# Two transformer layers with cross-attention, expert routing, FiLM and long convolution

A Trainium2 kernel in Tile, and a series of changes to it. Each change is traced through the code, then its result is given.

The kernel takes 8 batches of 512 tokens through a cross-attention layer with routed experts, then through a second layer of top-32 attention, FiLM, a convolution, a feed-forward block and expert-choice experts. Each stage that `emit` runs is a Python generator, and `emit` interleaves the stages of different batches by sorting their steps on planned times, which fixes the order of the instructions in the code. TensorE does matmuls and transposes into one-bank PSUM tiles, ScalarE and VectorE evacuate and normalise, GpSimd takes elementwise side work and the gathers, the two layers meet in the DRAM tensors `mid_x` and `mid_h`, and the last experts gather from the DRAM tensor `tab`. Tile derives every semaphore from tile accesses and hands out slots per tag in code order, so buffer counts and the order made by `emit` decide whether all waits can end.

## The inputs

The reference program's inputs, by name, type and shape:

~~~text
x: float32 [8, 512, 256]
ctx_768: float32 [8, 64, 192]
mask_BxS2_bk0: bool [8, 64]
mask_BxS_bf1: bool [8, 512]
mask_BxS2_bf1: bool [8, 64]
L0_xattn_W_q: float32 [256, 512]
L0_xattn_W_k: float32 [192, 512]
L0_xattn_W_v: float32 [192, 512]
L0_xattn_W_o: float32 [512, 256]
L0_xattn_b_o: float32 [256]
L0_ffn_expert_sel: float32 [16, 256]
L0_ffn_keys: float32 [16, 256, 64]
L0_ffn_values: float32 [16, 64, 256]
L0_ffn_route_scale: float32 [1]
L1_xattn_Wq: float32 [256, 128]
L1_xattn_Wk: float32 [192, 128]
L1_xattn_Wv: float32 [192, 256]
L1_xattn_W_film_in: float32 [256, 512]
L1_xattn_b_film_in: float32 [512]
L1_xattn_W_film_out: float32 [256, 512]
L1_xattn_b_film_out: float32 [512]
L1_xattn_g_norm_in: float32 [256]
L1_xattn_b_norm_in: float32 [256]
L1_xattn_g_norm_out: float32 [256]
L1_xattn_b_norm_out: float32 [256]
L1_xattn_g_ffn: float32 [256]
L1_xattn_b_ffn: float32 [256]
L1_xattn_W1: float32 [256, 1024]
L1_xattn_b1: float32 [1024]
L1_xattn_W2: float32 [1024, 256]
L1_xattn_b2: float32 [256]
L1_xattn_log_dt: float32 [256]
L1_xattn_A_re: float32 [256, 64]
L1_xattn_A_im: float32 [256, 64]
L1_xattn_C_re: float32 [256, 64]
L1_xattn_C_im: float32 [256, 64]
L1_xattn_D_skip: float32 [256]
L1_xattn_mod_gate: float32 []
L1_ffn_gate_w: float32 [8, 256]
L1_ffn_ln_gamma: float32 [256]
L1_ffn_ln_beta: float32 [256]
L1_ffn_fc1s: float32 [8, 1024, 256]
L1_ffn_b1s: float32 [8, 1024]
L1_ffn_fc2s: float32 [8, 256, 1024]
L1_ffn_b2s: float32 [8, 256]
~~~

## The kernel

This version passes the check below. Parts that the changes do not touch are left out, as marked.

~~~python
import math
from types import SimpleNamespace
from contextlib import ExitStack
import concourse.bass as bass
import concourse.tile as tile
from concourse import mybir
from concourse._compat import with_exitstack
from concourse.masks import make_identity
F32 = mybir.dt.float32
I32 = mybir.dt.int32
U8 = mybir.dt.uint8
U16 = mybir.dt.uint16
F16 = mybir.dt.float16
BF16 = mybir.dt.bfloat16
AF = mybir.ActivationFunctionType
ALU = mybir.AluOpType
AX = mybir.AxisListType
PSUM = bass.MemoryType.PSUM
DRAM = bass.MemoryType.DRAM
P = 128
B, S, D = 8, 512, 256
NT = B * S
TPB = S // P
NTILE = NT // P
SC, DC = 64, 192
H0, H1 = 8, 4
NE0, NE1 = 16, 8
FF = 1024
NF = FF // P
NSTATE = 64
KTOP0 = 4
KTOP1 = 32
CAP = NT // NE1
NQ = CAP // P
ROW = D + NE1
EPS = 1e-5
FMAX = 3.4028234663852886e38
PAD = -1e30
LISTED = 8192
TOK_SHIFT = 2048.0
IN_TIME = (0, 1, 3, 2)
SEARCH_ROUNDS = 13
BUILD_STEPS = 175
ROUND = 12582912.0
INV2PI = 1.0 / (2.0 * math.pi)
PI_A = 6.28125
PI_B = 2.0 * math.pi - PI_A
SIN_MAX = 3.1415925
# ... lines 49 to 51 left out
def xattn_ffn_two_layers(ctx: ExitStack, tc: tile.TileContext, a: dict, out: bass.AP):
    nc = tc.nc
    def pool(stack, name, bufs=1, **kw):
        return stack.enter_context(tc.tile_pool(name=name, bufs=bufs, **kw))
# ... lines 56 to 62 left out
    def ps_t(i):
        return pt[i].tile([P, 512], F32, name="ps_t")
    def ps_m(i=None):
        if i is None:
            turn[0] += 1
            i = turn[0] % 2
        return pm[i].tile([P, 512], F32, name="ps_m")
    def ps_o():
        return po.tile([P, 512], F32, name="ps_o")
    def load(p, name, src, shape, dtype=F32, eng=None):
        t = p.tile(shape, dtype, name=name)
        (eng or nc.sync).dma_start(t, src)
        return t
    def spread_row(p, name, src, eng=None):
        return load(p, name, src.partition_broadcast(P), [P, src.shape[0]], F32, eng)
    def bcast(ap, shape):
        return ap.to_broadcast(shape)
    def of_half(h):
        return slice(0, TPB) if h is None else slice(h, TPB, 2)
    def js_of(h):
        return range(TPB)[of_half(h)]
    def tiles(b, h=None):
        s = of_half(h)
        return slice(b * TPB + s.start, b * TPB + s.stop, s.step)
    xr = a["x"].rearrange("(t p) d -> p t d", p=P)
    outr = out.rearrange("(t p) d -> p t d", p=P)
    mid_x = dram.tile([NT, D], F32, name="mid_x")
    midr = mid_x.rearrange("(t p) d -> p t d", p=P)
    mid_h = dram.tile([NT, 2 * D], U16, name="mid_h")
    tab = dram.tile([NT, ROW], F32, name="tab")
    tabr = tab.rearrange("(t p) d -> p t d", p=P)
    ident = const.tile([P, P], F32, name="ident")
    make_identity(nc, ident)
    ident_h = const.tile([P, P], BF16, name="ident_h")
    nc.vector.tensor_copy(ident_h, ident)
    mhalf = const.tile([P, 1], F32, name="mhalf")
    nc.gpsimd.memset(mhalf, -0.5)
    Kf = const.tile([P, 12, D], F32, name="Kf")
    scores = const.tile([P, NTILE, NE1], F32, name="scores")
    def key_bias(p, src, name):
        m8 = p.tile([P, B * SC], U8, name=name + "_u8")
        nc.scalar.dma_start(m8, src.partition_broadcast(P))
        mb = p.tile([P, B * SC], F32, name=name)
        nc.vector.tensor_scalar(mb, m8, 1.0, FMAX, ALU.subtract, ALU.mult)
        return mb
    def inv_sqrt(dst, var):
        nc.gpsimd.tensor_scalar(dst, var, EPS, None, ALU.add)
        nc.gpsimd.tensor_tensor(dst, dst, bcast(mhalf, dst.shape), ALU.pow)
    class Norm:
        def __init__(self, name, twice=False, scale_only=False):
            self.mv = const.tile([P, NTILE, 2], F32, name="mv_" + name)
            self.rs = const.tile([P, NTILE], F32, name="rs_" + name)
            self.nm = None if scale_only else const.tile([P, NTILE], F32, name="nm_" + name)
            self.r2 = const.tile([P, NTILE], F32, name="r2_" + name) if twice else None
        def rows(self, src, t):
            st = small.tile([P, 6], F32, name="bnst")
            nc.vector.bn_stats(st, src)
            nc.vector.bn_aggr(self.mv[:, t, :], st)
        def close(self, b, h=None, shift=True):
            sl = tiles(b, h)
            inv_sqrt(self.rs[:, sl], self.mv[:, sl, 1])
            if self.nm is not None and shift:
                nc.vector.scalar_tensor_tensor(
                    self.nm[:, sl], self.mv[:, sl, 0], -1.0, self.rs[:, sl], ALU.mult, ALU.mult
                )
            if self.r2 is not None:
                r2 = self.r2[:, sl]
                nc.gpsimd.tensor_tensor(r2, self.rs[:, sl], self.rs[:, sl], ALU.mult)
                nc.gpsimd.tensor_tensor(r2, r2, self.mv[:, sl, 1], ALU.mult)
                inv_sqrt(r2, r2)
        def apply(self, dst, src, t):
            nc.scalar.activation(
                dst, src, AF.Identity, bias=self.nm[:, t : t + 1], scale=self.rs[:, t : t + 1]
            )
# ... lines 137 to 139 left out
    def transposed(i, dst, rows, evict=None):
        n = len(rows) * P
        for k in range(D // P):
            ps = ps_t((i + k) % 2 if i > 1 else i)
            for j, r in enumerate(rows):
                nc.tensor.transpose(ps[:, j * P : (j + 1) * P], r[:, k * P : (k + 1) * P], ident)
            if evict is None:
                nc.scalar.copy(dst[:, k, :], ps[:, :n])
            else:
                evict(dst[:, k, :], ps[:, :n], k)
    def mm(ps, pairs):
        n = len(pairs)
        for i, (lhsT, rhs) in enumerate(pairs):
            nc.tensor.matmul(ps, lhsT, rhs, start=(i == 0), stop=(i == n - 1))
    center = [const.tile([P, P], F32, name="center%d" % i) for i in range(2)]
    nc.vector.tensor_scalar(center[0], ident, 1.0 / D, None, ALU.subtract)
    nc.gpsimd.memset(center[1], -1.0 / D)
    def centered(w, n):
        for c in range(0, n, 512):
            cols = slice(c, min(c + 512, n))
            pss = []
            for m in range(2):
                ps = ps_m()[:, : cols.stop - c]
                mm(ps, [(center[(k + m) % 2], w[:, k, cols]) for k in range(2)])
                pss.append(ps)
            for m in range(2):
                nc.vector.tensor_copy(w[:, m, cols], pss[m])
    def emit(parts):
        due = []
        for i, (g, n, t0, t1) in enumerate(parts):
            due += [(t0 + (t1 - t0) * (k + 0.5) / n, i) for k in range(n)]
        for _, i in sorted(due):
            next(parts[i][0], None)
        for p in parts:
            assert next(p[0], "done") == "done", p
    def two_layers(first, rhs, n=TPB):
        acc = [ps_o() for _ in range(n // 2)]
        for f in range(NF):
            h = first(f)
            yield
            for j in range(n):
                nc.tensor.matmul(
                    acc[j // 2][:, (j % 2) * D : (j % 2 + 1) * D],
                    h[:, j * P : (j + 1) * P],
                    rhs[:, f, :],
                    start=(f == 0 and j % 2 == 0),
                    stop=(f == NF - 1 and j % 2 == 1),
                )
            yield
        return [v.rearrange("p (i d) -> p i d", i=2) for v in acc]
    eb = pool(ctx, "early_b")
    kblk = eb.tile([P, B, H1, SC], F32, name="kblk")
    nc.gpsimd.memset(kblk, 0.0)
    V1T = eb.tile([P, 2, B * SC], F32, name="V1T")
# ... lines 194 to 201 left out
    def load_x(b):
        xs[b] = xa.tile([P, TPB, D], F32, name="xa")
        nc.sync.dma_start(xs[b], xr[:, tiles(b), :])
    def load_xT(b):
        xts[b] = xt.tile([P, 2, S], F32, name="xT")
        nc.sync.dma_start(xts[b], xTr[:, :, b * S : (b + 1) * S])
    cw = pool(sl, "a0_c")
    M0 = cw.tile([P, 2, B, H0, SC], F32, name="M0")
    VO = cw.tile([P, B, H0 // 2, D], F32, name="VO")
    with ExitStack() as s0:
# ... lines 212 to 229 left out
        kT = wp.tile([P, 4, B * SC], F32, name="kT")
        vT = wp.tile([P, 4, B * SC], F32, name="vT")
        sq = wp.tile([P, 4], F32, name="sq")
# ... lines 233 to 271 left out
    spread = fw.tile([3 * NE0, NF, P], BF16, name="spread")
    with ExitStack() as st:
        sp_i = pool(st, "f0_i").tile([3 * NE0, FF], I32, name="sp_i")
# ... lines 275 to 277 left out
    def conv_kernel(stack):
        kg = pool(stack, "kg")
        shp = [P, D]
        dskip = kg.tile([1, D], F32, name="dskip")
        Kt = kg.tile([P, TPB, D], F32, name="Kt")
        jv = kg.tile([P, 32], F32, name="jv")
        hv = kg.tile([P, 16], F32, name="hv")
        ph = kg.tile([P, 1], F32, name="ph")
        av = kg.tile(shp, F32, name="av")
        bv = kg.tile(shp, F32, name="bv")
        uc = kg.tile(shp, F32, name="uc")
        us = kg.tile(shp, F32, name="us")
        U = kg.tile([P, D // 2, 16], F32, name="U")
        kts = []
        def tt(o, i0, i1, op, eng=nc.vector):
            tc.keep_in_program_order(eng.tensor_tensor(o, i0, i1, op))
        def ts(o, i0, s1, s2, op0, op1=ALU.bypass, eng=nc.vector):
            tc.keep_in_program_order(eng.tensor_scalar(o, i0, s1, s2, op0, op1))
        def reduced(k, w):
            ts(k, w, INV2PI, ROUND, ALU.mult, ALU.add)
            yield
            ts(k, k, ROUND, None, ALU.subtract)
            yield
            nc.vector.scalar_tensor_tensor(w, k, -PI_A, w, ALU.mult, ALU.add)
            yield
            nc.vector.scalar_tensor_tensor(w, k, -PI_B, w, ALU.mult, ALU.add)
            yield
            ts(w, w, SIN_MAX, -SIN_MAX, ALU.min, ALU.max)
        def params():
            nc.sync.dma_start(dskip, a["D_skip"].rearrange("(o d) -> o d", o=1))
            nc.gpsimd.iota(jv, [[1, 32]], base=0, channel_multiplier=0, allow_small_or_imprecise_dtypes=True)
            nc.gpsimd.iota(hv, [[32, 16]], base=0, channel_multiplier=0, allow_small_or_imprecise_dtypes=True)
            nc.gpsimd.memset(ph[0:64], math.pi / 2)
            nc.gpsimd.memset(ph[64:128], 0.0)
            with ExitStack() as sp:
                yield from params_in(pool(sp, "kp"))
            kts.append(pool(stack, "kt"))
        def params_in(kp):
# ... lines 316 to 320 left out
            k, r, p, dt, den, t2 = (kp.tile(shp, F32, name="kp_%d" % i) for i in range(6))
            ki = kp.tile(shp, I32, name="kp_i")
# ... lines 323 to 390 left out
        def u_part(c):
# ... lines 392 to 395 left out
            def per_d(v):
                return bcast(v[:, dsl].unsqueeze(2), shape)
            hb = bcast(hv.unsqueeze(1), shape)
            e = kts[0].tile(shape, F32, name="k_e")
            w = kts[0].tile(shape, F32, name="k_w")
            cs = kts[0].tile(shape, F32, name="k_c")
# ... lines 402 to 406 left out
            yield from reduced(kts[0].tile(shape, F32, name="k_k"), w)
# ... lines 408 to 422 left out
        def v_part(c):
# ... lines 424 to 427 left out
            def per_d(v):
                return bcast(v[:, dsl].unsqueeze(2), shape)
            jb = bcast(jv.unsqueeze(1), shape)
            e = kts[0].tile(shape, F32, name="k_e")
            w = kts[0].tile(shape, F32, name="k_w")
# ... lines 433 to 439 left out
            yield from reduced(kts[0].tile(shape, F32, name="k_k"), w)
# ... lines 441 to 451 left out
        def transform():
            FW = []
            for j, name in enumerate(("k_e", "k_w", "k_c", "k_k")):
                FW.append(kts[0].tile([P, 1024], F32, name=name))
# ... lines 456 to 473 left out
    def attend0(b):
# ... lines 475 to 480 left out
        def weights(j):
            ps = ps_m(0)
            mm(
                ps,
                [
                    (xT[:, k, j * P : (j + 1) * P], M0[:, k, b, :, :].rearrange("p h j -> p (h j)"))
                    for k in range(2)
                ],
            )
            sc = a0t.tile([P, H0, SC], F32, name="sc", bufs=4)
            nc.vector.scalar_tensor_tensor(
                sc,
                ps.rearrange("p (h j) -> p h j", h=H0),
                n_a0.rs[:, b * TPB + j : b * TPB + j + 1],
                bcast(mb0[:, b * SC : (b + 1) * SC].unsqueeze(1), [P, H0, SC]),
                ALU.mult,
                ALU.add,
            )
            mx = small.tile([P, H0], F32, name="mx0")
            nc.vector.tensor_reduce(mx, sc, AX.X, ALU.max)
            nc.vector.tensor_tensor(sc, sc, bcast(mx.unsqueeze(2), [P, H0, SC]), ALU.subtract)
            nc.scalar.activation(sc, sc, AF.Exp)
            sm = small.tile([P, H0], F32, name="sm0")
            nc.vector.tensor_reduce(sm, sc, AX.X, ALU.add)
            nc.vector.reciprocal(sm, sm)
            nc.gpsimd.tensor_tensor(sc, sc, bcast(sm.unsqueeze(2), [P, H0, SC]), ALU.mult)
            return sc
        def values(j, sc):
# ... lines 509 to 512 left out
            eT = a0t.tile([P, 4, P], F32, name="eT")
# ... lines 514 to 519 left out
        for j in range(TPB + 2):
# ... lines 521 to 523 left out
            if j > 1:
                values(j - 2, scs.pop(j - 2))
                yield
        n_f0.close(b)
    routed = {}
    def route0(b):
        xb = xs[b]
        xT = f0t.tile([P, 2, S], F32, name="xT0")
        transposed(1, xT, [xb[:, j, :] for j in range(TPB)])
        yield
        psr = ps_m(1)
        for j in range(TPB):
            mm(
                psr[:, j * NE0 : (j + 1) * NE0],
                [(xT[:, k, j * P : (j + 1) * P], selT[:, k, :]) for k in range(2)],
            )
        NP = NE0 + 8 - KTOP0
        lg = f0t.tile([P, TPB, NP], F32, name="lg")
        nc.gpsimd.memset(lg[:, :, NE0:NP], PAD)
        rs = n_f0.rs[:, tiles(b)]
        nc.vector.tensor_tensor(
            lg[:, :, 0:NE0],
            psr[:, : TPB * NE0].rearrange("p (j e) -> p j e", j=TPB),
            bcast(rs.unsqueeze(2), [P, TPB, NE0]),
            ALU.mult,
        )
        w = f0t.tile([P, TPB, NE0], F32, name="w")
        nc.scalar.activation(w, lg[:, :, 0:NE0], AF.Exp, scale=-1.0)
        nc.vector.tensor_scalar(w, w, 1.0, None, ALU.add)
        nc.vector.reciprocal(w, w)
        m8 = f0t.tile([P, TPB, 8], F32, name="m8")
        wrk = f0t.tile([P, TPB, NP], F32, name="wrk")
        for j in range(TPB):
            nc.vector.max(m8[:, j, :], lg[:, j, :])
        nc.vector.memset(m8[:, :, KTOP0:8], PAD)
        for j in range(TPB):
            nc.vector.match_replace(wrk[:, j, :], m8[:, j, :], lg[:, j, :], 2.0 * PAD)
        sel = f0t.tile([P, TPB, NE0], F32, name="sel")
        nc.vector.tensor_tensor(sel, wrk[:, :, 0:NE0], lg[:, :, 0:NE0], ALU.not_equal)
        nc.vector.tensor_tensor(w, w, sel, ALU.mult)
        sm = small.tile([P, TPB], F32, name="sm1")
        nc.vector.tensor_reduce(sm, w, AX.X, ALU.add)
        nc.vector.tensor_scalar(sm, sm, 1e-9, None, ALU.max)
        nc.vector.reciprocal(sm, sm)
        nc.vector.scalar_tensor_tensor(sm, sm, rsc, rs, ALU.mult, ALU.mult)
        nc.vector.tensor_tensor(w, w, bcast(sm.unsqueeze(2), [P, TPB, NE0]), ALU.mult)
        w3 = f0t.tile([P, TPB, 3, NE0], BF16, name="w3")
        for i in range(3):
            nc.vector.tensor_copy(w3[:, :, i, :], w)
            if i < 2:
                nc.vector.tensor_tensor(w, w, w3[:, :, i, :], ALU.subtract)
        yield
        pw = pt[1].tile([P, 1024], BF16, name="ps_t")
        for j in range(TPB):
            nc.tensor.transpose(
                pw[: 3 * NE0, j * P : (j + 1) * P], w3[:, j].rearrange("p i e -> p (i e)"), ident_h
            )
        wT = f0t.tile([3 * NE0, S], BF16, name="wT")
        nc.scalar.copy(wT, pw[: 3 * NE0, :S])
        routed[b] = xT, wT
    def experts0(b):
        xb = xs[b]
        xT, wT = routed.pop(b)
        def first(f):
            ps = ps_m(1)
            mm(ps, [(keys[:, k, f * P : (f + 1) * P], xT[:, k, :]) for k in range(2)])
            wB = ps_m(1)
            mm(wB, [(spread[:, f, :], wT)])
            h = f0t.tile([P, S], F32, name="hT", bufs=3)
            nc.scalar.activation(h, ps, AF.Relu)
            nc.vector.tensor_tensor(h, h, wB, ALU.mult)
            return h
        for i, acc in enumerate((yield from two_layers(first, vals))):
            pair = xb[:, 2 * i : 2 * i + 2, :]
            nc.vector.tensor_tensor(pair, acc, pair, ALU.add)
            for j in (2 * i, 2 * i + 1):
                n_a1.rows(xb[:, j, :], b * TPB + j)
        n_a1.close(b)
        nc.sync.dma_start(midr[:, tiles(b), :], xb)
        x2 = xb.rearrange("p j d -> p (j d)").bitcast(U16).rearrange("p (j d i) -> p j d i", j=TPB, i=2)
        for i in range(2):
            for j in range(0, TPB, 2):
                xh = f0t.tile([P, 2, D], U16, name="xh", bufs=1)
                nc.scalar.copy(xh, x2[:, j : j + 2, :, i])
                t = b * TPB + j
                nc.sync.dma_start(
                    mid_h.rearrange("(t p) d -> p t d", p=P)[:, t : t + 2, i * D : (i + 1) * D], xh
                )
    build = conv_kernel(sl)
    def staged(b):
        load_x(b)
        yield
    def staged_T(b):
        load_xT(b)
        yield
    ns = SimpleNamespace()
    s2l, s2r = ExitStack(), ExitStack()
    def convolving():
        sl.close()
        ns.xb_p = pool(ctx, "xb", 4)
        ns.xi_p = pool(ctx, "xi", 4)
        a1c = ns.a1c = pool(s2l, "a1_c")
        ns.wq1 = load(a1c, "wq1", a["Wq1"].rearrange("(k p) n -> p k n", p=P), [P, 2, P])
# ... lines 627 to 629 left out
        ns.mb1 = key_bias(a1c, a["mask2"], "mb1")
        tm8 = load(a1c, "tm8", a["tmask"], [P, NTILE], U8)
        ns.tm = a1c.tile([P, NTILE], F32, name="tm")
        nc.vector.tensor_scalar(ns.tm, tm8, 1.0 / H1, None, ALU.mult)
        with ExitStack() as st:
            tmp = pool(st, "a1_w")
# ... lines 636 to 659 left out
    def film_weights(tmp, wname, bname, name, gb=None):
        w = load(ns.a1c, name + "_w", a[wname].rearrange("(k p) n -> p k n", p=P), [P, 2, 2 * D])
        brow = ns.a1c.tile([65, 2 * D], F32, name=name + "_b")
        nc.sync.dma_start(brow[64:65, :], a[bname].rearrange("(o d) -> o d", o=1))
        nc.vector.tensor_scalar(brow[64:65, :], brow[64:65, :], ns.gate[64:65, :], None, ALU.mult)
        nc.vector.tensor_scalar(brow[64:65, :D], brow[64:65, :D], 1.0, None, ALU.add)
        nc.vector.tensor_scalar(w, w, ns.gate, None, ALU.mult)
        if gb is not None:
            for rows, v in ((slice(0, P), w), (slice(64, 65), brow[64:65].unsqueeze(1))):
                n = rows.stop - rows.start
                s, h = v[:, :, :D], v[:, :, D:]
                g, b_ = (bcast(t[rows].unsqueeze(1), [n, v.shape[1], D]) for t in gb)
                t = tmp.tile([P, 2, D], F32, name=name + "_t")[rows, : v.shape[1]]
                nc.vector.tensor_tensor(t, s, b_, ALU.mult)
# ... lines 674 to 676 left out
    def film(which, b):
        w, brow = ns.films[which]
        ps = ps_m(0)
        mm(ps[0:SC, :], [(V1T[:, k, b * SC : (b + 1) * SC], w[:, k, :]) for k in range(2)])
        F = ns.a1t.tile([65, 2 * D], F32, name="F" + which, bufs=1)
        nc.scalar.copy(F[0:SC, :], ps[0:SC, :])
        nc.gpsimd.tensor_copy(F[64:65, :], brow[64:65, :])
        return F
    xbs, xis, ams = {}, {}, {}
    def attend1(b):
        xb = xbs[b] = ns.xb_p.tile([P, TPB, D], F32, name="xb")
        nc.sync.dma_start(xb, midr[:, tiles(b), :])
        xi = xis[b] = ns.xi_p.tile([P, TPB, D], F32, name="xi")
        uT = ns.a1t.tile([P, 2, S], F32, name="uT", bufs=1)
        u2 = uT.rearrange("p k t -> p (k t)").bitcast(U16).rearrange("p (k n i) -> p k n i", k=2, i=2)
        for k in range(D // P):
            uh = ns.a1t.tile([P, 2, S], U16, name="uh", bufs=1)
            for i in range(2):
                nc.sync.dma_start(
                    uh[:, i, :],
                    mid_h[b * S : (b + 1) * S, i * D + k * P : i * D + (k + 1) * P],
                    transpose=True,
                )
            for i in range(2):
                nc.scalar.copy(u2[:, k, :, i], uh[:, i])
        psq = ps_m(0)
        mm(psq, [(ns.wq1[:, k, :], uT[:, k, :]) for k in range(2)])
        qT = ns.a1t.tile([P, S], F32, name="qT", bufs=1)
        nc.scalar.copy(qT, psq)
        yield
        am = ns.a1t.tile([P, TPB, SC], F32, name="am", bufs=1)
        scs = []
        for j in range(TPB):
            ps = ps_m(0)
            mm(
                ps[:, : H1 * SC],
                [(qT[:, j * P : (j + 1) * P], kblk[:, b].rearrange("p h j -> p (h j)"))],
            )
            sc = ns.a1t.tile([P, H1, SC], F32, name="sc1", bufs=5)
            nc.vector.scalar_tensor_tensor(
                sc,
                ps[:, : H1 * SC].rearrange("p (h j) -> p h j", h=H1),
                n_a1.rs[:, b * TPB + j : b * TPB + j + 1],
                bcast(ns.mb1[:, b * SC : (b + 1) * SC].unsqueeze(1), [P, H1, SC]),
                ALU.mult,
                ALU.add,
            )
            scs.append(sc)
        yield
        ex = ns.a1t.tile([P, TPB, H1, SC], F32, name="ex", bufs=1)
        chosen = {}
        def weights(j):
            e = ex[:, j]
            nc.gpsimd.tensor_tensor(e, e, chosen.pop(j), ALU.mult)
            sm = small.tile([P, H1], F32, name="sm2")
            nc.vector.tensor_reduce(sm, e, AX.X, ALU.add)
            nc.vector.reciprocal(sm, sm)
            t = b * TPB + j
            nc.vector.tensor_scalar(sm, sm, ns.tm[:, t : t + 1], None, ALU.mult)
            nc.vector.tensor_scalar(am[:, j, :], e[:, 0, :], sm[:, 0:1], None, ALU.mult)
            for h in range(1, H1):
                nc.vector.scalar_tensor_tensor(
                    am[:, j, :], e[:, h, :], sm[:, h : h + 1], am[:, j, :], ALU.mult, ALU.add
                )
        for j in range(TPB):
            sc = scs[j]
            wrk = ns.a1t.tile([P, H1, SC], F32, name="wrk1", bufs=2)
            for i in range(0, KTOP1, 8):
                top = small.tile([P, H1, 8], F32, name="top")
                for h in range(H1):
                    m8 = top[:, h, :]
                    src = sc if i == 0 else wrk
                    nc.vector.max(m8, src[:, h, :])
                    nc.vector.match_replace(wrk[:, h, :], m8, src[:, h, :], -FMAX)
                if i == 0:
                    nc.gpsimd.tensor_tensor(
                        ex[:, j], sc, bcast(top[:, :, 0:1], [P, H1, SC]), ALU.subtract
                    )
                    if j == TPB - 1:
                        nc.scalar.activation(ex, ex, AF.Exp)
                elif j == TPB - 1:
                    weights(i // 8 - 1)
                yield
            chosen[j] = ns.a1t.tile([P, H1, SC], BF16, name="in1", bufs=5)
            nc.vector.tensor_tensor(chosen[j], wrk, sc, ALU.not_equal)
        weights(TPB - 1)
        yield
        Fin = film("in", b)
        pa = ps_t(0)
        for j in range(TPB):
            nc.tensor.transpose(pa[0:SC, j * P : (j + 1) * P], am[:, j, :], ident)
        amT = ams[b] = ns.a1t.tile([65, S], F32, name="amT")
        nc.scalar.copy(amT[0:SC, :], pa[0:SC, :])
        nc.gpsimd.memset(amT[64:65, :], 1.0)
        for j in range(TPB):
            t = b * TPB + j
            ps = ps_m(0)
            mm(ps, [(amT[:, j * P : (j + 1) * P], Fin)])
            v = xi[:, j, :]
            n_a1.apply(v, xb[:, j, :], t)
            nc.vector.scalar_tensor_tensor(v, v, n_a1.r2[:, t : t + 1], ps[:, :D], ALU.mult, ALU.mult)
            nc.vector.tensor_tensor(v, v, ps[:, D:], ALU.add)
    Kf8 = Kf[:, 0:8, :].rearrange("p (c f) d -> p f c d", c=2)
    KfX = Kf[:, 4:12, :].rearrange("p (c f) d -> p f c d", c=2)
    def convolve(b):
        xb, xi, amT = xbs[b], xis[b], ams.pop(b)
        Fout = film("out", b)
        fold = [ns.cvt.tile([P, 2, D], F32, name="fold%d" % i, bufs=1) for i in range(2)]
        nc.vector.tensor_tensor(fold[0], xi[:, 0:2, :], xi[:, 2:4, :], ALU.add)
        nc.gpsimd.tensor_tensor(fold[1], xi[:, 0:2, :], xi[:, 2:4, :], ALU.subtract)
        yield
        yf = [None] * 8
        for f in range(4):
# ... lines 790 to 799 left out
            for o, (kk, op) in enumerate(((Kf8, ALU.subtract), (KfX, ALU.add))):
                t = ns.cvt.tile([P, 2, D], F32, name="t%d" % o)
                nc.vector.tensor_tensor(t, xf, kk[:, f], ALU.mult)
                y = ns.cvt.tile([P, D], F32, name="yf", bufs=10)
# ... lines 804 to 806 left out
        for h in range(2):
# ... lines 808 to 811 left out
            even = ns.cvt.tile([P, D], F32, name="even")
            nc.scalar.copy(even, ps[:, :D])
            for j, op in ((h, ALU.add), (h + 2, ALU.subtract)):
                t = b * TPB + j
                yv = ns.cvt.tile([P, D], F32, name="yv")
                nc.vector.tensor_tensor(yv, even, ps[:, D:], op)
                u = ns.cvt.tile([P, D], F32, name="u")
                n_a1.apply(u, xb[:, j, :], t)
                psf = ps_m(0)
                mm(psf, [(amT[:, j * P : (j + 1) * P], Fout)])
                nc.vector.tensor_tensor(yv, yv, psf[:, :D], ALU.mult)
                nc.vector.tensor_tensor(yv, yv, psf[:, D:], ALU.add)
                nc.gpsimd.tensor_tensor(xi[:, j, :], yv, u, ALU.add)
                n_f1.rows(xi[:, j, :], t)
                yield
            if b == B - 1:
                n_f1.close(b, h)
        if b < B - 1:
            n_f1.close(b)
    def dense1(b, h=None):
        xb, xi, js = xbs[b], xis[b], js_of(h)
        n = len(js)
        hn = ns.f1t.tile([P, TPB, D], F32, name="hn", bufs=1)
        for i, j in enumerate(js):
            n_f1.apply(hn[:, i, :], xi[:, j, :], b * TPB + j)
            nc.gpsimd.tensor_tensor(xi[:, j, :], xi[:, j, :], ns.b2, ALU.add)
        def affine(dst, src, k):
            nc.scalar.activation(dst, src, AF.Identity, bias=ns.bff[:, k : k + 1], scale=ns.gff[:, k : k + 1])
        hT = ns.f1t.tile([P, 2, S], F32, name="hT1")[:, :, : n * P]
        transposed(1, hT, [hn[:, i, :] for i in range(n)], affine)
        yield
        for j in js:
            nc.gpsimd.tensor_tensor(xb[:, j, :], xb[:, j, :], ns.bout, ALU.add)
        def first(f):
            ps = ps_m(1)[:, : n * P]
            mm(ps, [(ns.w1[:, k, f * P : (f + 1) * P], hT[:, k, :]) for k in range(2)])
            g = ns.f1t.tile([P, S], F32, name="gT", bufs=3)[:, : n * P]
            nc.scalar.activation(g, ps, AF.Gelu, bias=ns.b1[:, f : f + 1])
            return g
        for i, acc in enumerate((yield from two_layers(first, ns.w2, n))):
            pair = js[2 * i : 2 * i + 2]
            rows = xi[:, pair[0] : pair[-1] + 1 : pair.step, :]
            nc.vector.tensor_tensor(rows, acc, rows, ALU.add)
            for j in pair:
                n_out.rows(xi[:, j, :], b * TPB + j)
        n_out.close(b, h, shift=h is None)
    zs = {}
    def settle(b, h=None):
        xb, xi, js = xbs[b], xis[b], js_of(h)
        if b not in zs:
            zs[b] = ns.zt_p.tile([P, TPB, D], F32, name="z")
        for j in js:
            t = b * TPB + j
            r = ns.zt_p.tile([P, D], F32, name="r_out", bufs=2)
            if h is None:
                n_out.apply(r, xi[:, j, :], t)
                nc.gpsimd.tensor_tensor(r, r, ns.gout, ALU.mult)
                nc.vector.tensor_tensor(xb[:, j, :], xb[:, j, :], r, ALU.add)
            else:
                nc.vector.scalar_tensor_tensor(
                    r, xi[:, j, :], n_out.mv[:, t, 0:1], ns.gout, ALU.subtract, ALU.mult
                )
                nc.vector.scalar_tensor_tensor(
                    xb[:, j, :], r, n_out.rs[:, t : t + 1], xb[:, j, :], ALU.mult, ALU.add
                )
            n_z.rows(xb[:, j, :], t)
            yield
        n_z.close(b, h)
        for j in js:
            n_z.apply(zs[b][:, j, :], xb[:, j, :], b * TPB + j)
    zTs, zts = {}, {}
    def offer(b, h=None):
        xb, z, js = xbs[b], zs[b], js_of(h)
        if b not in zTs:
            zTs[b] = ns.zt_p.tile([P, TPB // 2, 2, 2 * P], F32, name="zT")
            zts[b] = ns.zt_p.tile([P, TPB, ROW], F32, name="zt")
        for g in range(2) if h is None else [h]:
            transposed(1, zTs[b][:, g], [xb[:, j, :] for j in js_of(g)])
        yield
        for j in js:
            nc.gpsimd.tensor_tensor(xb[:, j, :], xb[:, j, :], z[:, j, :], ALU.add)
        zt = zts[b]
        ps = ps_m(1)
        for j in js:
            mm(
                ps[:, j * NE1 : (j + 1) * NE1],
                [(zTs[b][:, j % 2, k, j // 2 * P : (j // 2 + 1) * P], ns.gwT[:, k, :]) for k in range(2)],
            )
        lg = small.tile([P, TPB, NE1], F32, name="lg1")
        part = of_half(h)
        nc.vector.tensor_tensor(
            lg[:, part],
            ps[:, : TPB * NE1].rearrange("p (j e) -> p j e", j=TPB)[:, part],
            bcast(n_z.rs[:, tiles(b, h)].unsqueeze(2), [P, len(js), NE1]),
            ALU.mult,
        )
        nc.scalar.activation(lg[:, part], lg[:, part], AF.Tanh)
        sc = scores[:, b * TPB : (b + 1) * TPB, :]
        for i, j, n, di in {None: ((0, 0, 2, 1), (2, 3, 1, 1), (3, 2, 1, 1)), 0: ((0, 0, 2, 3),), 1: ((1, 1, 2, 1),)}[h]:
            dj = 1 if h is None else 2
            to, fr = slice(i, i + (n - 1) * di + 1, di), slice(j, j + (n - 1) * dj + 1, dj)
            nc.vector.tensor_scalar(sc[:, to, :], lg[:, fr, :], 1.0, 0.5, ALU.add, ALU.mult)
            nc.gpsimd.tensor_copy(zt[:, fr, D:], sc[:, to, :])
        for j in js:
            t = b * TPB + j
            nc.scalar.activation(zt[:, j, :D], z[:, j, :], AF.Identity, scale=n_z.r2[:, t : t + 1])
        sl = tiles(b, h)
        nc.sync.dma_start(outr[:, sl, :], xb[:, part])
        nc.sync.dma_start(tabr[:, sl, :], zt[:, part])
    def once(action):
        action()
        yield
    def fc_weights(e):
        f1 = ns.wpool.tile([P, 2, FF], F32, name="fc1")
        nc.sync.dma_start(f1, a["fc1T"][e].rearrange("(k p) n -> p k n", p=P))
        f2 = ns.wpool.tile([P, NF, D], F32, name="fc2")
        nc.sync.dma_start(f2, a["fc2T"][e].rearrange("(c p) n -> p c n", p=P))
        return f1, f2
    def transposed_scores(h):
        pst = ps_t(0)
        nc.tensor.transpose(
            pst[:, :P], scores.rearrange("p t e -> p (t e)")[:, h * P : (h + 1) * P], ident
        )
        nc.vector.tensor_copy(ns.sT[:, h * P : (h + 1) * P], pst[:, :P])
    def constants(p):
        def iota(name, shape, dtype, pattern, base=0, mul=0):
            t = p.tile(shape, dtype, name=name)
            nc.gpsimd.iota(
                t, pattern, base=base, channel_multiplier=mul, allow_small_or_imprecise_dtypes=True
            )
            return t
        ns.iota_s = iota("iota_s", [P, P, NTILE], F16, [[1, P], [0, NTILE]])
        ns.qi = iota("qi", [P, NQ], F32, [[1, NQ]], base=LISTED // P)
        ns.tok = p.tile([P, NTILE], F32, name="tok")
        tok4 = ns.tok.rearrange("p (b i) -> p b i", i=TPB)
        for i, j in enumerate(IN_TIME):
            nc.gpsimd.iota(
                tok4[:, :, i],
                [[S, B]],
                base=j * P - int(TOK_SHIFT),
                channel_multiplier=1,
                allow_small_or_imprecise_dtypes=True,
            )
        ns.ones_h = p.tile([P, P], F16, name="ones_h")
        nc.gpsimd.memset(ns.ones_h, 1.0)
        ns.behind = []
        for i, sign in enumerate((1, -1)):
            t = p.tile([P, P], F16, name="behind%d" % i)
            nc.gpsimd.memset(t, -1.0)
            nc.gpsimd.affine_select(
                out=t, in_=t, compare_op=ALU.is_gt, fill=0.0, base=0,
                pattern=[[-sign, P]], channel_multiplier=sign,
            )
            nc.vector.scalar_tensor_tensor(t, ident, float(LISTED), t, ALU.mult, ALU.add)
            ns.behind.append(t)
        same_i = iota("same_i", [P, P], I32, [[1, P]], base=P, mul=-1)
        nc.vector.tensor_scalar(same_i, same_i, NE1 - 1, None, ALU.bitwise_and)
        ns.same = p.tile([P, P], F16, name="same")
        nc.vector.tensor_scalar(ns.same, same_i, 0.0, None, ALU.is_equal)
        third = iota("third", [P, 3], F32, [[1, 3]], base=1)
        ns.step = p.tile([P, SEARCH_ROUNDS, 3], F32, name="step")
        for r in range(SEARCH_ROUNDS):
            nc.vector.tensor_scalar(ns.step[:, r, :], third, 2.0 ** (-1 - 2 * r), None, ALU.mult)
        ns.seg = p.tile([P, NE1, 2 * NTILE], F32, name="seg")
        nc.gpsimd.memset(ns.seg, 1.0)
        nc.gpsimd.memset(ns.seg[:, :, 0:1], 0.0)
    def ending():
        s2l.close()
        last = ns.last = pool(ctx, "last")
        ns.gam = load(last, "gam", a["gamma"], [P, 2])
        ns.bet = load(last, "bet", a["beta"], [P, 2])
        ns.bb1 = load(last, "bb1", a["b1s"], [P, NE1 * NF])
        ns.bb2 = last.tile([P, NE1, D], F32, name="bb2")
        nc.sync.dma_start(ns.bb2.rearrange("p e d -> p (e d)"), a["b2s"].partition_broadcast(P))
        ns.wpool = pool(ctx, "fc_w", 2)
        ns.fcs = {e: fc_weights(e) for e in range(2)}
        constants(last)
        ns.sT = last.tile([P, 2 * P], F32, name="sT")
        rehearsal = last.tile([P, D], F32, name="rehearsal")
        none = last.tile([P, 1], I32, name="none")
        nc.gpsimd.memset(none, 0)
        for _ in range(2):
            nc.gpsimd.indirect_dma_start(
                out=rehearsal,
                out_offset=None,
                in_=mid_x[:, :],
                in_offset=bass.IndirectOffsetOnAxis(ap=none, axis=0),
            )
        transposed_scores(0)
    T2 = 8.0
    parts = [(build, BUILD_STEPS, 0.8, 7.4)]
# ... lines 1003 to 1013 left out
    for b in range(B):
        t = T2 + b
        parts += [(attend1(b), 20, t + 0.05, t + 1), (convolve(b), 12, t + 1.2, t + 2.2)]
        if b < B - 1:
            parts += [
                (dense1(b), 18, t + 2.25, t + 3.25),
                (settle(b), 5, t + 3.3, t + 3.45),
                (offer(b), 2, t + 3.7, t + 3.9) if b < B - 2 else (offer(b), 2, t + 3.5, t + 3.6),
            ]
        else:
            for h in range(2):
                u = t + 2.0 + 0.5 * h
                parts += [
                    (dense1(b, h), 18, u, u + 0.55),
                    (settle(b, h), 3, u + 0.65, u + 0.7),
                    (offer(b, h), 2, u + 0.75, u + 0.8),
                ]
    parts.append((once(ending), 1, T2 + B + 1.3, T2 + B + 1.3))
    emit(parts)
    s2r.close()
    transposed_scores(1)
    sT, last = ns.sT, ns.last
    thr = last.tile([P, 1], F32, name="thr")
    nc.vector.memset(thr, 0.0)
    for r in range(SEARCH_ROUNDS):
        cnt = small.tile([P, 3], F16, name="cnt")
        for i in range(3):
            ge = small.tile([P, 2 * P], F16, name="ge")
            nc.vector.scalar_tensor_tensor(
                ge,
                sT,
                thr,
                bcast(ns.step[:, r, i : i + 1], [P, 2 * P]),
                ALU.subtract,
                ALU.is_ge,
                accum_out=cnt[:, i : i + 1],
            )
        pso = ps_o()
        mm(pso[:, :3], [(ns.same, cnt)])
        ok = small.tile([P, 3], F32, name="ok")
        taken = small.tile([P, 1], F32, name="taken")
        nc.vector.tensor_scalar(ok, pso[:, :3], CAP - 0.5, None, ALU.is_ge, ALU.add, accum_out=taken)
        nc.vector.scalar_tensor_tensor(thr, taken, 2.0 ** (-1 - 2 * r), thr, ALU.mult, ALU.add)
    pst = ps_t(1)
    nc.tensor.transpose(pst[:, :P], bcast(thr, [P, P]), ident)
    shp = [P, NE1, NTILE]
    slot = last.tile(shp, F16, name="slot")
    part = last.tile([P, 2, NE1, NTILE], I32, name="part")
    with ExitStack() as s7:
        sp = pool(s7, "sel_p")
        cat = sp.tile([P, NE1, 2, NTILE], F16, name="cat")
        by_e = scores.rearrange("p t e -> p e t")
        tbb = bcast(pst[:, :NE1].unsqueeze(2), shp)
        nc.vector.tensor_tensor(cat[:, :, 0, :], by_e, tbb, ALU.is_gt)
        nc.vector.tensor_tensor(cat[:, :, 1, :], by_e, tbb, ALU.is_equal)
# ... lines 1069 to 1076 left out
        run = sp.tile([P, NE1, 2, NTILE], F32, name="run")
# ... lines 1078 to 1082 left out
        pos = sp.tile(shp, I32, name="pos")
# ... lines 1084 to 1086 left out
        nc.vector.tensor_copy(slot, part[:, 0])
    wk2 = pool(ctx, "x_t", 2)
    yp = pool(ctx, "x_y", 3 * NQ)
    def listed(e):
        shape = [P, NTILE, NQ]
        tokq = wk2.tile(shape, F16, name="tokq")
        pin = tc.keep_in_program_order
        ins = nc.vector.tensor_tensor(
            tokq, bcast(part[:, 1, e, :].unsqueeze(2), shape), bcast(ns.qi.unsqueeze(1), shape), ALU.is_equal
        )
        pin(ins)
        pin(nc.vector.tensor_tensor(tokq, tokq, bcast(ns.tok.unsqueeze(2), shape), ALU.mult))
        pso = ps_o()
        n = NTILE // 2
        for g in range(2):
            ts = slice(g * n, (g + 1) * n)
            hot = wk2.tile([P, P, n], F16, name="hot%d" % g)
            ins = nc.vector.tensor_tensor(
                hot,
                ns.iota_s[:, :, ts],
                bcast(slot[:, e, ts].unsqueeze(1), [P, P, n]),
                ALU.is_equal,
            )
            pin(ins)
            for t in range(g * n, (g + 1) * n):
                nc.tensor.matmul(
                    pso[:, :NQ], hot[:, :, t - g * n], tokq[:, t, :], start=(t == 0), stop=(t == NTILE - 1)
                )
        idx = wk2.tile([P, NQ], I32, name="idx", bufs=3)
        nc.vector.tensor_scalar(idx, pso[:, :NQ], TOK_SHIFT, None, ALU.add)
        ys = []
        for q in range(NQ):
            y = yp.tile([P, ROW], F32, name="y")
            nc.gpsimd.indirect_dma_start(
                out=y,
                out_offset=None,
                in_=tab[:, :],
                in_offset=bass.IndirectOffsetOnAxis(ap=idx[:, q : q + 1], axis=0),
            )
            ys.append(y)
        return idx, ys
    lists = {0: listed(0)}
    for e in range(NE1):
        f1, f2 = ns.fcs.pop(e)
        if e + 1 < NE1:
            lists[e + 1] = listed(e + 1)
        idx, ys = lists.pop(e)
        def affine(dst, src, k):
            nc.scalar.activation(
                dst, src, AF.Identity, bias=ns.bet[:, k : k + 1], scale=ns.gam[:, k : k + 1]
            )
        yT = wk2.tile([P, 2, CAP], F32, name="yT")
        transposed(2, yT, ys, affine)
        gT = wk2.tile([P, NF, CAP], F32, name="gT2")
# ... lines 1141 to 1145 left out
        for q in range(NQ):
            pso = ps_o()
            mm(pso[:, :D], [(gT[:, f, q * P : (q + 1) * P], f2[:, f, :]) for f in range(NF)])
            o = wk2.tile([P, D], F32, name="o", bufs=2 * NQ)
# ... lines 1150 to 1160 left out
def _places():
    import numpy as np
    p = np.arange(P)
    return np.concatenate([p, P + p, S - 1 - p, S - P - 1 - p])
# ... lines 1165 to 1186 left out
    def c(v):
        return np.ascontiguousarray(v)
    def cols(v):
        return c(v.reshape(-1, P).T)
    def twice(v):
        return c(np.concatenate([v.T, v.T], axis=0))
# ... lines 1193 to 1245 left out
def kernel(**inputs):
# ... lines 1247 to 1250 left out
    args = {
        n: nc.dram_tensor(f"in_{n}", v.shape, mybir.dt.from_np(v.dtype), kind="ExternalInput").ap()
        for n, v in arrays.items()
    }
    out = nc.dram_tensor("out_0", (NT, D), F32, kind="ExternalOutput").ap()
# ... lines 1256 to 1263 left out
~~~

## The check

Each version is built for the chip and then run in the instruction-level simulator with its race detector on. The run must end, and the outputs must be finite and agree with the reference within bounds. A version can fail by a data race (a PSUM bank conflict among them), a semaphore race, a deadlock, NaN or inf, wrong values, a read of memory that it has not written, or a refusal by the build. The simulator fills memory that was never written with NaN and refuses most reads of bytes that still belong to an earlier tile. Tile gives a tile its slot at its first write; tiles of one tag take their slots in the order in which the code first writes them, while other ready work may be reordered; a deadlock over slots is found when the kernel is built.

## Change 1, to the kernel above

~~~diff
--- before.py
+++ after.py
@@ -88,7 +88,7 @@
     outr = out.rearrange("(t p) d -> p t d", p=P)
     mid_x = dram.tile([NT, D], F32, name="mid_x")
     midr = mid_x.rearrange("(t p) d -> p t d", p=P)
-    mid_h = dram.tile([NT, 2 * D], U16, name="mid_h")
+    mid_h = dram.tile([NT, 2 * D], BF16, name="mid_h")
     tab = dram.tile([NT, ROW], F32, name="tab")
     tabr = tab.rearrange("(t p) d -> p t d", p=P)
     ident = const.tile([P, P], F32, name="ident")
@@ -603,8 +603,8 @@
         x2 = xb.rearrange("p j d -> p (j d)").bitcast(U16).rearrange("p (j d i) -> p j d i", j=TPB, i=2)
         for i in range(2):
             for j in range(0, TPB, 2):
-                xh = f0t.tile([P, 2, D], U16, name="xh", bufs=1)
-                nc.scalar.copy(xh, x2[:, j : j + 2, :, i])
+                xh = f0t.tile([P, 2, D], BF16, name="xh", bufs=1)
+                nc.scalar.copy(xh.bitcast(U16), x2[:, j : j + 2, :, i])
                 t = b * TPB + j
                 nc.sync.dma_start(
                     mid_h.rearrange("(t p) d -> p t d", p=P)[:, t : t + 2, i * D : (i + 1) * D], xh
@@ -690,7 +690,7 @@
         uT = ns.a1t.tile([P, 2, S], F32, name="uT", bufs=1)
         u2 = uT.rearrange("p k t -> p (k t)").bitcast(U16).rearrange("p (k n i) -> p k n i", k=2, i=2)
         for k in range(D // P):
-            uh = ns.a1t.tile([P, 2, S], U16, name="uh", bufs=1)
+            uh = ns.a1t.tile([P, 2, S], BF16, name="uh", bufs=1)
             for i in range(2):
                 nc.sync.dma_start(
                     uh[:, i, :],
@@ -698,7 +698,7 @@
                     transpose=True,
                 )
             for i in range(2):
-                nc.scalar.copy(u2[:, k, :, i], uh[:, i])
+                nc.scalar.copy(u2[:, k, :, i], uh[:, i].bitcast(U16))
         psq = ps_m(0)
         mm(psq, [(ns.wq1[:, k, :], uT[:, k, :]) for k in range(2)])
         qT = ns.a1t.tile([P, S], F32, name="qT", bufs=1)
~~~

The change retypes `mid_h`, `xh` and `uh` from `U16` to `BF16`, with each ScalarE copy viewing its `xh` or `uh` operand as `U16` through `bitcast`. Two things are to be checked: whether both ScalarE copies have the same integer type on input and output, and whether the store to `mid_h` and the transposing load into `uh` carry every 16-bit pattern unaltered under `BF16`.

`x2` views `xb` as `U16`, so `nc.scalar.copy(xh.bitcast(U16), x2[:, j : j + 2, :, i])` has `U16` on both sides, and so has `nc.scalar.copy(u2[:, k, :, i], uh[:, i].bitcast(U16))`. Integers below 65536 are exact in ScalarE's fp32, so both copies pass every pattern on.

The store reads the tile `xh` itself, which is now `BF16`, into a `BF16` `mid_h`. Equal types need no cast, but the simulator takes the source's elements as bfloat16 numbers. One of the two values of `i` picks the lower half of each fp32 word, which is 16 arbitrary mantissa bits. A bfloat16 is NaN when its 8 exponent bits are all ones and its 7 mantissa bits are not all zero: 2 × 127 = 254 of 65536 patterns. One `xh` holds 128 × 2 × 256 = 65536 elements, so 254 NaN are expected in each tile of lower halves.

The check admits no NaN, so the version fails at `xh`. A chip's DMA would move the bytes unaltered and `u2` would rejoin the halves; only the simulator's rule is broken.

Verdict: it produces NaN or inf.

Result: the version produced NaN or inf.

~~~text
NonfiniteError: xh_1131 has 257 nan elements, 0.39215087890625%
~~~

## Change 2, to the kernel above

~~~diff
--- before.py
+++ after.py
@@ -9,7 +9,6 @@
 F32 = mybir.dt.float32
 I32 = mybir.dt.int32
 U8 = mybir.dt.uint8
-U16 = mybir.dt.uint16
 F16 = mybir.dt.float16
 BF16 = mybir.dt.bfloat16
 AF = mybir.ActivationFunctionType
@@ -88,7 +87,6 @@
     outr = out.rearrange("(t p) d -> p t d", p=P)
     mid_x = dram.tile([NT, D], F32, name="mid_x")
     midr = mid_x.rearrange("(t p) d -> p t d", p=P)
-    mid_h = dram.tile([NT, 2 * D], U16, name="mid_h")
     tab = dram.tile([NT, ROW], F32, name="tab")
     tabr = tab.rearrange("(t p) d -> p t d", p=P)
     ident = const.tile([P, P], F32, name="ident")
@@ -548,9 +546,7 @@
             ALU.mult,
         )
         w = f0t.tile([P, TPB, NE0], F32, name="w")
-        nc.scalar.activation(w, lg[:, :, 0:NE0], AF.Exp, scale=-1.0)
-        nc.vector.tensor_scalar(w, w, 1.0, None, ALU.add)
-        nc.vector.reciprocal(w, w)
+        nc.scalar.activation(w, lg[:, :, 0:NE0], AF.Sigmoid)
         m8 = f0t.tile([P, TPB, 8], F32, name="m8")
         wrk = f0t.tile([P, TPB, NP], F32, name="wrk")
         for j in range(TPB):
@@ -600,15 +596,6 @@
                 n_a1.rows(xb[:, j, :], b * TPB + j)
         n_a1.close(b)
         nc.sync.dma_start(midr[:, tiles(b), :], xb)
-        x2 = xb.rearrange("p j d -> p (j d)").bitcast(U16).rearrange("p (j d i) -> p j d i", j=TPB, i=2)
-        for i in range(2):
-            for j in range(0, TPB, 2):
-                xh = f0t.tile([P, 2, D], U16, name="xh", bufs=1)
-                nc.scalar.copy(xh, x2[:, j : j + 2, :, i])
-                t = b * TPB + j
-                nc.sync.dma_start(
-                    mid_h.rearrange("(t p) d -> p t d", p=P)[:, t : t + 2, i * D : (i + 1) * D], xh
-                )
     build = conv_kernel(sl)
     def staged(b):
         load_x(b)
@@ -688,17 +675,7 @@
         nc.sync.dma_start(xb, midr[:, tiles(b), :])
         xi = xis[b] = ns.xi_p.tile([P, TPB, D], F32, name="xi")
         uT = ns.a1t.tile([P, 2, S], F32, name="uT", bufs=1)
-        u2 = uT.rearrange("p k t -> p (k t)").bitcast(U16).rearrange("p (k n i) -> p k n i", k=2, i=2)
-        for k in range(D // P):
-            uh = ns.a1t.tile([P, 2, S], U16, name="uh", bufs=1)
-            for i in range(2):
-                nc.sync.dma_start(
-                    uh[:, i, :],
-                    mid_h[b * S : (b + 1) * S, i * D + k * P : i * D + (k + 1) * P],
-                    transpose=True,
-                )
-            for i in range(2):
-                nc.scalar.copy(u2[:, k, :, i], uh[:, i])
+        transposed(0, uT, [xb[:, j, :] for j in range(TPB)])
         psq = ps_m(0)
         mm(psq, [(ns.wq1[:, k, :], uT[:, k, :]) for k in range(2)])
         qT = ns.a1t.tile([P, S], F32, name="qT", bufs=1)
@@ -845,7 +822,7 @@
         def first(f):
             ps = ps_m(1)[:, : n * P]
             mm(ps, [(ns.w1[:, k, f * P : (f + 1) * P], hT[:, k, :]) for k in range(2)])
-            g = ns.f1t.tile([P, S], F32, name="gT", bufs=3)[:, : n * P]
+            g = ns.f1t.tile([P, S], F32, name="gT", bufs=4)[:, : n * P]
             nc.scalar.activation(g, ps, AF.Gelu, bias=ns.b1[:, f : f + 1])
             return g
         for i, acc in enumerate((yield from two_layers(first, ns.w2, n))):
~~~

The change drops `mid_h`, builds `uT` by TensorE transposes of `xb`, computes `w` with `AF.Sigmoid`, and gives `gT` four buffers. Two things are to be checked: whether `transposed(0, ...)` fills `uT` with the layout and values that the `ns.wq1` product expects, using loaded `xb` rows and a free `ps_t` slot, and whether the fourth `gT` buffer fits in SBUF.

`xb[:, j, :]` holds tokens `j * P` to `j * P + 127` of the batch, loaded from `midr`. For k = 0 and 1, four transposes put features `k * P` to `k * P + 127` of tile j at columns `j * P`, so `ps` becomes 128 features by 512 tokens in one 2 KiB bank. `nc.scalar.copy(dst[:, k, :], ps[:, :n])` with n = 512 fills `uT[:, k, :]`: features on partitions and tokens on columns, as the product with `ns.wq1[:, k, :]` contracts them. Tile makes the transposes wait for the load; `xb` has four slots, and the last reads of batch b - 4's `xb`, in `offer(b - 4)`, stand earlier in the code. The `ps_t` of k = 1 can wait for that of k = 0, because the copy that releases it stands earlier and no `yield` comes before `qT` is copied.

A `gT` slot takes 512 × 4 = 2 KiB per partition. `uh`, 2 × 512 × 2 = 2 KiB, leaves `ns.a1t`, so the two pools behind the interleaved `attend1` and `dense1` need the same sum.

`AF.Sigmoid` of `lg` is 1 / (1 + exp(-lg)), which the three removed instructions computed, so `w` keeps its values up to the error of the activation tables.

Verdict: it passes the check.

Result: the version passed the check.

## Change 3, on top of change 2

~~~diff
--- before.py
+++ after.py
@@ -678,10 +678,10 @@
         transposed(0, uT, [xb[:, j, :] for j in range(TPB)])
         psq = ps_m(0)
         mm(psq, [(ns.wq1[:, k, :], uT[:, k, :]) for k in range(2)])
-        qT = ns.a1t.tile([P, S], F32, name="qT", bufs=1)
+        qT = ns.a1t.tile([P, S], F32, name="qT")
         nc.scalar.copy(qT, psq)
         yield
-        am = ns.a1t.tile([P, TPB, SC], F32, name="am", bufs=1)
+        am = ns.a1t.tile([P, TPB, SC], F32, name="am")
         scs = []
         for j in range(TPB):
             ps = ps_m(0)
@@ -700,43 +700,33 @@
             )
             scs.append(sc)
         yield
-        ex = ns.a1t.tile([P, TPB, H1, SC], F32, name="ex", bufs=1)
-        chosen = {}
-        def weights(j):
-            e = ex[:, j]
-            nc.gpsimd.tensor_tensor(e, e, chosen.pop(j), ALU.mult)
+        for j in range(TPB):
+            t = b * TPB + j
+            sc = scs[j]
+            wrk = ns.a1t.tile([P, H1, SC], F32, name="wrk1", bufs=3)
+            top = ns.a1t.tile([P, H1, KTOP1], F32, name="top", bufs=3)
             sm = small.tile([P, H1], F32, name="sm2")
-            nc.vector.tensor_reduce(sm, e, AX.X, ALU.add)
-            nc.vector.reciprocal(sm, sm)
-            t = b * TPB + j
-            nc.vector.tensor_scalar(sm, sm, ns.tm[:, t : t + 1], None, ALU.mult)
-            nc.vector.tensor_scalar(am[:, j, :], e[:, 0, :], sm[:, 0:1], None, ALU.mult)
-            for h in range(1, H1):
-                nc.vector.scalar_tensor_tensor(
-                    am[:, j, :], e[:, h, :], sm[:, h : h + 1], am[:, j, :], ALU.mult, ALU.add
-                )
-        for j in range(TPB):
-            sc = scs[j]
-            wrk = ns.a1t.tile([P, H1, SC], F32, name="wrk1", bufs=2)
+            nmx = small.tile([P, H1], F32, name="nmx")
             for i in range(0, KTOP1, 8):
-                top = small.tile([P, H1, 8], F32, name="top")
                 for h in range(H1):
-                    m8 = top[:, h, :]
+                    m8 = top[:, h, i : i + 8]
                     src = sc if i == 0 else wrk
                     nc.vector.max(m8, src[:, h, :])
                     nc.vector.match_replace(wrk[:, h, :], m8, src[:, h, :], -FMAX)
                 if i == 0:
-                    nc.gpsimd.tensor_tensor(
-                        ex[:, j], sc, bcast(top[:, :, 0:1], [P, H1, SC]), ALU.subtract
-                    )
-                    if j == TPB - 1:
-                        nc.scalar.activation(ex, ex, AF.Exp)
-                elif j == TPB - 1:
-                    weights(i // 8 - 1)
+                    nc.vector.tensor_scalar(nmx, top[:, :, 0], -1.0, None, ALU.mult)
                 yield
-            chosen[j] = ns.a1t.tile([P, H1, SC], BF16, name="in1", bufs=5)
-            nc.vector.tensor_tensor(chosen[j], wrk, sc, ALU.not_equal)
-        weights(TPB - 1)
+            nc.vector.tensor_tensor(wrk, wrk, sc, ALU.not_equal)
+            for h in range(H1):
+                nc.scalar.activation(
+                    top[:, h, :], top[:, h, :], AF.Exp, bias=nmx[:, h : h + 1], accum_out=sm[:, h : h + 1]
+                )
+                nc.scalar.activation(sc[:, h, :], sc[:, h, :], AF.Exp, bias=nmx[:, h : h + 1])
+            nc.vector.reciprocal(sm, sm)
+            nc.vector.tensor_scalar(sm, sm, ns.tm[:, t : t + 1], None, ALU.mult)
+            nc.gpsimd.tensor_tensor(wrk, wrk, bcast(sm.unsqueeze(2), [P, H1, SC]), ALU.mult)
+            nc.gpsimd.tensor_tensor(sc, sc, wrk, ALU.mult)
+            nc.vector.tensor_reduce(am[:, j, :], sc.rearrange("p h j -> p j h"), AX.X, ALU.add)
         yield
         Fin = film("in", b)
         pa = ps_t(0)
@@ -794,6 +784,7 @@
                 nc.vector.tensor_tensor(yv, even, ps[:, D:], op)
                 u = ns.cvt.tile([P, D], F32, name="u")
                 n_a1.apply(u, xb[:, j, :], t)
+                nc.gpsimd.tensor_tensor(xb[:, j, :], xb[:, j, :], ns.bout, ALU.add)
                 psf = ps_m(0)
                 mm(psf, [(amT[:, j * P : (j + 1) * P], Fout)])
                 nc.vector.tensor_tensor(yv, yv, psf[:, :D], ALU.mult)
@@ -806,7 +797,7 @@
         if b < B - 1:
             n_f1.close(b)
     def dense1(b, h=None):
-        xb, xi, js = xbs[b], xis[b], js_of(h)
+        xi, js = xis[b], js_of(h)
         n = len(js)
         hn = ns.f1t.tile([P, TPB, D], F32, name="hn", bufs=1)
         for i, j in enumerate(js):
@@ -817,8 +808,6 @@
         hT = ns.f1t.tile([P, 2, S], F32, name="hT1")[:, :, : n * P]
         transposed(1, hT, [hn[:, i, :] for i in range(n)], affine)
         yield
-        for j in js:
-            nc.gpsimd.tensor_tensor(xb[:, j, :], xb[:, j, :], ns.bout, ALU.add)
         def first(f):
             ps = ps_m(1)[:, : n * P]
             mm(ps, [(ns.w1[:, k, f * P : (f + 1) * P], hT[:, k, :]) for k in range(2)])
@@ -943,7 +932,7 @@
             ns.behind.append(t)
         same_i = iota("same_i", [P, P], I32, [[1, P]], base=P, mul=-1)
         nc.vector.tensor_scalar(same_i, same_i, NE1 - 1, None, ALU.bitwise_and)
-        ns.same = p.tile([P, P], F16, name="same")
+        ns.same = p.tile([P, P], F32, name="same")
         nc.vector.tensor_scalar(ns.same, same_i, 0.0, None, ALU.is_equal)
         third = iota("third", [P, 3], F32, [[1, 3]], base=1)
         ns.step = p.tile([P, SEARCH_ROUNDS, 3], F32, name="step")
@@ -1013,7 +1002,7 @@
     thr = last.tile([P, 1], F32, name="thr")
     nc.vector.memset(thr, 0.0)
     for r in range(SEARCH_ROUNDS):
-        cnt = small.tile([P, 3], F16, name="cnt")
+        cnt = small.tile([P, 3], F32, name="cnt")
         for i in range(3):
             ge = small.tile([P, 2 * P], F16, name="ge")
             nc.vector.scalar_tensor_tensor(
@@ -1067,24 +1056,22 @@
     def listed(e):
         shape = [P, NTILE, NQ]
         tokq = wk2.tile(shape, F16, name="tokq")
-        pin = tc.keep_in_program_order
         ins = nc.vector.tensor_tensor(
             tokq, bcast(part[:, 1, e, :].unsqueeze(2), shape), bcast(ns.qi.unsqueeze(1), shape), ALU.is_equal
         )
-        pin(ins)
-        pin(nc.vector.tensor_tensor(tokq, tokq, bcast(ns.tok.unsqueeze(2), shape), ALU.mult))
+        tc.keep_in_program_order(ins)
+        nc.vector.tensor_tensor(tokq, tokq, bcast(ns.tok.unsqueeze(2), shape), ALU.mult)
         pso = ps_o()
         n = NTILE // 2
         for g in range(2):
             ts = slice(g * n, (g + 1) * n)
             hot = wk2.tile([P, P, n], F16, name="hot%d" % g)
-            ins = nc.vector.tensor_tensor(
+            nc.vector.tensor_tensor(
                 hot,
                 ns.iota_s[:, :, ts],
                 bcast(slot[:, e, ts].unsqueeze(1), [P, P, n]),
                 ALU.is_equal,
             )
-            pin(ins)
             for t in range(g * n, (g + 1) * n):
                 nc.tensor.matmul(
                     pso[:, :NQ], hot[:, :, t - g * n], tokq[:, t, :], start=(t == 0), stop=(t == NTILE - 1)
~~~

The change rewrites the `attend1` softmax around `top`, moves the `ns.bout` addition into `convolve`, makes `cnt` and `ns.same` `F32`, and pins fewer instructions in `listed`. Two things are to be checked: whether the exponentials summed from `top` are those of the entries that `wrk` marks in `sc`, and whether each `xb` row receives `ns.bout` once, after its last read without it.

Rounds i = 0, 8, 16, 24 each store a head's eight maxima in `top[:, h, i : i + 8]` and overwrite those entries of `wrk` with `-FMAX`. `top` then lists 32 values per head, and `not_equal` marks the same entries, except masked keys that already stood at `-FMAX`. Against an open key's maximum such a key's exponential is 0, so it adds nothing to `accum_out`. Both `Exp` calls take the bias `nmx`, and Tile holds the in-place write of `sc` behind the comparison that reads it. `sm` is therefore the sum of the marked exponentials.

In `convolve`, h = 0 visits j = 0 and 2 and h = 1 visits 1 and 3, so each row gets `ns.bout` once. The transposes and `n_a1.apply(v, xb[:, j, :], t)` stand earlier; the addition follows `n_a1.apply(u, xb[:, j, :], t)`, and Tile makes the write wait for that read. `dense1` no longer adds it.

`cnt` counts to 256 at most, exact in `F32`, and `ns.same` has the same type. In `listed`, reads still wait for writes through Tile's dependencies, pinned or not. `ns.a1t` loses `ex` and five `in1`, 4096 + 2560 bytes per partition, and gains a third `wrk1` and three `top`, 1024 + 1536; `qT` and `am` take the pool's default count, which is in the lines left out, and a second buffer of each, 2048 + 1024, still leaves the pool smaller.

Verdict: it passes the check.

Result: the version passed the check.

## Change 4, to the kernel above

~~~diff
--- before.py
+++ after.py
@@ -1101,13 +1101,12 @@
         for g in range(2):
             ts = slice(g * n, (g + 1) * n)
             hot = wk2.tile([P, P, n], F16, name="hot%d" % g)
-            ins = nc.vector.tensor_tensor(
+            nc.vector.tensor_tensor(
                 hot,
                 ns.iota_s[:, :, ts],
                 bcast(slot[:, e, ts].unsqueeze(1), [P, P, n]),
                 ALU.is_equal,
             )
-            pin(ins)
             for t in range(g * n, (g + 1) * n):
                 nc.tensor.matmul(
                     pso[:, :NQ], hot[:, :, t - g * n], tokq[:, t, :], start=(t == 0), stop=(t == NTILE - 1)
~~~

The change stops pinning the VectorE comparisons that write `hot0` and `hot1` in `listed`, while both `tokq` instructions stay pinned in program order. Two things are to be checked: whether the slots of `hot0`, `hot1` and `tokq` can always be released when the comparisons are free to move, and whether each matmul into `pso` still waits for the `hot` half it reads.

`wk2` gives `tokq`, `hot0` and `hot1` two slots each. In the code, `hot0` of expert e is read by the matmuls t = 0 to 15, `hot1` by t = 16 to 31 and `tokq` by all 32, and all of these stand before `listed(e + 1)` begins. Beyond its slot a comparison needs only `ns.iota_s` and `slot`, both written earlier. Slots of one tag follow code order even when a comparison moves, so a request of expert e + 2 waits only for matmuls of expert e. Those need a `tokq` and a `ps_o` requested earlier still. `y` needs 4 + 4 of its 12 slots. Every wait points backwards in the code, and no circle can form.

Each matmul reads `hot[:, :, t - g * n]`, index 0 to 15 of the tile that its comparison writes. Tile takes the wait from that access; the pin only ordered instructions. All 32 matmuls write `pso[:, :NQ]` between `start=(t == 0)` and `stop=(t == NTILE - 1)`, and the Trainium skill (TensorE: Matmul & The Clock Gate) states that matmuls complete in program order, so the sum is whole.

Verdict: it passes the check.

Result: the version passed the check.

## Change 5, on top of change 2

~~~diff
--- before.py
+++ after.py
@@ -546,7 +546,9 @@
             ALU.mult,
         )
         w = f0t.tile([P, TPB, NE0], F32, name="w")
-        nc.scalar.activation(w, lg[:, :, 0:NE0], AF.Sigmoid)
+        nc.scalar.activation(w, lg[:, :, 0:NE0], AF.Exp, scale=-1.0)
+        nc.vector.tensor_scalar(w, w, 1.0, None, ALU.add)
+        nc.vector.reciprocal(w, w)
         m8 = f0t.tile([P, TPB, 8], F32, name="m8")
         wrk = f0t.tile([P, TPB, NP], F32, name="wrk")
         for j in range(TPB):
@@ -806,7 +808,7 @@
         if b < B - 1:
             n_f1.close(b)
     def dense1(b, h=None):
-        xb, xi, js = xbs[b], xis[b], js_of(h)
+        xi, js = xis[b], js_of(h)
         n = len(js)
         hn = ns.f1t.tile([P, TPB, D], F32, name="hn", bufs=1)
         for i, j in enumerate(js):
@@ -817,8 +819,6 @@
         hT = ns.f1t.tile([P, 2, S], F32, name="hT1")[:, :, : n * P]
         transposed(1, hT, [hn[:, i, :] for i in range(n)], affine)
         yield
-        for j in js:
-            nc.gpsimd.tensor_tensor(xb[:, j, :], xb[:, j, :], ns.bout, ALU.add)
         def first(f):
             ps = ps_m(1)[:, : n * P]
             mm(ps, [(ns.w1[:, k, f * P : (f + 1) * P], hT[:, k, :]) for k in range(2)])
~~~

The change computes `w` from `AF.Exp`, an addition and a reciprocal instead of `AF.Sigmoid`, and removes from `dense1` the loop adding `ns.bout` to `xb`. Two things are to be checked: whether `w` still holds the sigmoid of `lg` before `sel` multiplies it, and whether `xb` contains every term of the output that `settle` and `offer` take from it.

The activation writes exp(-lg) into `w` through `scale=-1.0`, `tensor_scalar` adds 1.0, and `reciprocal` gives 1 / (1 + exp(-lg)). The addition and the reciprocal each read the `w` that the instruction before wrote, and Tile orders them. That is the sigmoid of `lg`, present before `nc.vector.tensor_tensor(w, w, sel, ALU.mult)`, so the first place holds.

`attend1` loads `xb` from `midr` as the residual. In the version it starts from, `dense1` then added `ns.bout` to `xb[:, j, :]` for every j in `js`. `settle` normalises `xi` into `r`, multiplies it by `ns.gout` and adds it to `xb`; `ns.bout` is the shift that belongs to that scale. With the loop removed, `dense1` leaves `xb` alone, so `settle` makes `xb` the residual plus the scaled `r`, without the shift.

`n_z.rows(xb[:, j, :], t)` takes its statistics from that sum, `n_z.apply` forms `z` from it, and `offer` adds `z` and stores `xb` to `outr`. All 4096 rows lack a 256-wide term, both directly and through `z`, and the transposes for the expert scores read the same `xb`. The output is wrong by far more than rounding.

Verdict: it gives wrong values.

Result: the version gave wrong values.

~~~text
output 0 (8, 512, 256): relative error 5.248e-02 (under 2e-2 is asked for); farthest at (5, 202, 63): 4.854580402374268 for 2.411365032196045
~~~
